# A change to a kernel

A Trainium2 kernel in raw Bass. Each change is traced through the code before it is run; then its result is given, and at the end why.

## The inputs

From the reference program:

~~~python
kernel_name = 'mk_gnn_ffn_d1_gnn_r16_01e7d6'
~~~

The reference program's inputs, by name, type and shape:

~~~text
x: float32 [625, 512]
src: int32 [10625]
dst: int32 [10625]
L0_gnn_eps: float32 []
L0_gnn_W1: float32 [512, 1024]
L0_gnn_b1: float32 [1024]
L0_gnn_g1: float32 [1024]
L0_gnn_be1: float32 [1024]
L0_gnn_W2: float32 [1024, 512]
L0_gnn_b2: float32 [512]
L0_gnn_g2: float32 [512]
L0_gnn_be2: float32 [512]
L0_ffn_Wr: float32 [512, 64]
L0_ffn_sWg: float32 [2, 512, 512]
L0_ffn_sWu: float32 [2, 512, 512]
L0_ffn_sWd: float32 [2, 512, 512]
L0_ffn_Wg: float32 [64, 512, 512]
L0_ffn_Wu: float32 [64, 512, 512]
L0_ffn_Wd: float32 [64, 512, 512]
~~~

## The kernel

This version passes the check below. Parts that the changes do not touch are left out, as marked.

~~~python
import concourse.bass as bass
from concourse import mybir
from contextlib import ExitStack
f32 = mybir.dt.float32
f32r = mybir.dt.float32r
bf16 = mybir.dt.bfloat16
i16 = mybir.dt.int16
i32 = mybir.dt.int32
u32 = mybir.dt.uint32
ALU = mybir.AluOpType
ACT = mybir.ActivationFunctionType
AX = mybir.AxisListType
def gnn_moe_kernel(nc, x_in, src_in, dst_in, eps_in, W1, b1, g1, be1, W2, b2, g2, be2,
                   Wr, sWg, sWu, sWd, Wg, Wu, Wd, out):
    N, D = x_in.shape
    NE = src_in.shape[0]
    H = W1.shape[1]
    E = Wg.shape[0]
    NS = sWg.shape[0]
    TOPK = 6
    EPS = 1e-5
    P = 125
    T = N // P
    C = NE // P
    assert N == T * P and NE == C * P and D == 512 and H == 2 * D and E == 64
    KD = D // 128
    KH = H // 128
    U = 11
    CP = -(-C // U) * U
    HALF = 314
    NP = 2 * HALF
    CAP = 88
    TILES = -(-N // CAP)
    ROWS = TILES * CAP
    DUMMY = N
    TAB = DUMMY + CAP
    MAXOV = 128
    NR = 9
    NSH = NS * T
    ITEM0 = 4 + 3 * NS
    ITEMS = ITEM0 + 3 * E
    ctx = ExitStack()
    with ctx:
        base = [-(-nc.sbuf_base // 64) * 64]
        def region(size):
            at = base[0]
            base[0] = at + -(-size // 64) * 64
            assert base[0] <= nc.sbuf_usable_end, base[0]
            return at
        class Region:
            def __init__(self, size):
                self.start, self.end = region(size), 0
                self.end = base[0]
                self.at = self.start
            def rewind(self):
                self.at = self.start
            def place(self, name, shape, dt):
                n = mybir.dt.size(dt)
                for s in shape[1:]:
                    n *= s
                t = nc.alloc_sbuf_tensor_at(name, shape, dt, offset=self.at)
                self.at += -(-n // 32) * 32
                assert self.at <= self.end, (name, self.at - self.end)
                return t
        rMisc = Region(11136)
# ... lines 66 to 71 left out
        rOh = Region(CP * N * 2)
# ... lines 73 to 79 left out
        before = m("before", [P, P], bf16)
# ... lines 81 to 92 left out
        after = m("after", [C, 1], f32)
# ... lines 94 to 96 left out
        blen = m("blen", [1, T], f32)
        brow_i = m("brow_i", [1, 3 * T], i32)
        dcol = m("dcol", [P, CP], f32)
        scol = m("scol", [P, CP], f32)
        st6 = m("st6", [128, T, 6], f32)
        mv = m("mv", [128, T, 2], f32)
        veps = m("veps", [128, T], f32)
        vroot = m("vroot", [128, T], f32)
        rstd = m("rstd", [128, T], f32)
        vtmp = m("vtmp", [128, T], f32)
        marks = m("marks", [1, T + 2], f32)
        bscale = m("bscale", [128, KH + KD], f32)
        bshift = m("bshift", [128, KH + KD], f32)
        ovrow = m("ovrow", [1, 2 * MAXOV + 1], i32)
        lidx = m("lidx", [CAP, 1], i32)
        gidx = [m(f"gidx{i}", [CAP, 1], i32) for i in range(2)]
        sidx = [m(f"sidx{i}", [CAP, 1], i32) for i in range(2)]
        wr_f = m("wr_f", [128, KD, E], f32)
        wr_hi = m("wr_hi", [128, KD, E], f32r)
        wr_lo = m("wr_lo", [128, KD, E], f32r)
        x_sb = rX.place("x_sb", [P, T, D], f32)
        h0 = rH0.place("h0", [P, T, D], f32)
        rH0.rewind()
        xn = rH0.place("xn", [P, T, D], f32)
        rH0.rewind()
        raw7 = rH0.place("raw7", [128, KD, 512], f32)
        aT = [rAT.place(f"aT{i}", [P, T, P], f32) for i in range(2)]
        ablk = rAT.place("ablk", [P, N], f32)
        rAT.rewind()
        raw8 = rAT.place("raw8", [128, KD, 512], f32)
        rAT.rewind()
        lpre = rAT.place("lpre", [E, ROWS, 2], f32)
        rAT.rewind()
        zb = rAT.place("zb", [128, 2, NP], f32)
        rAT.rewind()
        z2 = rAT.place("z2", [128, KD, NP], f32)
        rAT.rewind()
        ohk = rAT.place("ohk", [P, TOPK, T, E], bf16)
# ... lines 135 to 138 left out
        rHT.rewind()
        xnT_hi = rHT.place("xnT_hi", [128, KD, NP], f32r)
        xnT_lo = rHT.place("xnT_lo", [128, KD, NP], f32r)
        raw = [rRaw.place(f"raw{i}", [128, KD, 512], f32) for i in range(2)]
        win = rWin.place("win", [P, CP, P], bf16)
        rWin.rewind()
        r1_hi = rWin.place("r1_hi", [128, KH, NP], f32r)
        rWin.rewind()
        hs = [rWin.place(f"hs{i}", [128, D], f32) for i in range(2)]
        ysb = [rWin.place(f"ysb{i}", [CAP, D], f32) for i in range(2)]
        hTj_hi = rWin.place("hTj_hi", [128, KD, 128], f32r)
        hTj_lo = rWin.place("hTj_lo", [128, KD, 128], f32r)
        raw6 = rWin.place("raw6", [128, KD, 512], f32)
        oh = rOh.place("oh", [P, CP, N], bf16)
        rOh.rewind()
        raw += [rOh.place(f"raw{i}", [128, KD, 512], f32) for i in range(2, 6)]
        raw += [raw6, raw7, raw8]
        wt_hi = [rOh.place(f"wt_hi{i}", [128, KD, 512], f32r) for i in range(3)]
        wt_lo = [rOh.place(f"wt_lo{i}", [128, KD, 512], f32r) for i in range(3)]
        tail = rOh.at
        r1_lo = rOh.place("r1_lo", [128, KH, NP], f32r)
        rOh.at = tail
        xg = [rOh.place(f"xg{i}", [CAP, D], f32) for i in range(2)]
        xT_hi = [rOh.place(f"xT_hi{i}", [128, KD, CAP], f32r) for i in range(2)]
        xT_lo = [rOh.place(f"xT_lo{i}", [128, KD, CAP], f32r) for i in range(2)]
        lgT = rOh.place("lgT", [E, NP], f32)
        prob = rOh.place("prob", [P, T, E], f32)
        maskb = rOh.place("maskb", [P, T, E], bf16)
        slotv = rOh.place("slotv", [P, T, E], f32)
        top8 = rOh.place("top8", [P, T, 8], f32)
        top8i = rOh.place("top8i", [P, T, 8], u32)
        top8f = rOh.place("top8f", [P, T, 8], f32)
        psum1 = rOh.place("psum1", [P, 5, T], f32)
        dest = rOh.place("dest", [P, TOPK, T], f32)
        dest_i = rOh.place("dest_i", [P, TOPK * T], i32)
        pair = rOh.place("pair", [P, TOPK * T, 2], f32)
        extra = rOh.place("extra", [128, E], f32)
        incl = rOh.place("incl", [128, E], f32)
        one64 = rOh.place("one64", [128, E], f32)
        cmp64 = rOh.place("cmp64", [128, E], f32)
        prod64 = rOh.place("prod64", [128, E], f32)
        ocol = rOh.place("ocol", [128, 6], f32)
        idx_sb = rOh.place("idx_sb", [CAP, E], i32)
        gate_sb = rOh.place("gate_sb", [CAP, E], f32)
# ... lines 183 to 191 left out
        ps = ctx.enter_context(nc.psum_tensor("ps", [128, 8, 512], f32))
        x_tab = nc.dram_tensor("x_tab", [TAB, D], f32, kind="Internal").ap()
        out_tab = nc.dram_tensor("out_tab", [TAB, D], f32, kind="Internal").ap()
        slots = nc.dram_tensor("slots", [E * ROWS, 2], f32, kind="Internal").ap()
        def sem(name):
            return ctx.enter_context(nc.semaphore(name))
        s_edges, s_x, s_vec, s_eps, s_wr = (sem(n) for n in
                                            ("edges_in", "x_in", "vectors_in", "eps_in", "router_in"))
        s_raw = [sem(f"raw_in{i}") for i in range(NR)]
        s_pre = sem("prefilled")
        s_cst = sem("constants")
        s_v = sem("vector_step")
        s_a = sem("scalar_step")
        s_edgef, s_edgeT, s_bnd, s_bndT, s_bmx, s_bmxT, s_brow = (sem(n) for n in (
            "edges_float", "edges_T", "bounds", "bounds_T", "bounds_max", "bounds_row_T", "block_rows"))
        s_vecT, s_oh, s_win, s_adj, s_atc, s_at, s_h0 = (sem(n) for n in (
            "vectors_T", "onehot_src", "windows", "adjacency", "aT_copied", "aT_ready", "h0_ready"))
        s_ac, s_aT = sem("A_copied"), sem("A_transposed")
        s_agg, s_hhiT, s_hT = (sem(n) for n in ("aggregated", "hT_hi_ready", "hT_ready"))
        s_var, s_root = sem("variance"), sem("root")
        s_z, s_zc, s_sc, s_r, s_rhi, s_rlo = (sem(n) for n in (
            "z_product", "z_copied", "bn_scale", "relu_done", "relu_hi", "relu_lo"))
        s_h2T, s_x1 = sem("h2_T"), sem("x1_piece")
        s_xn, s_xnp, s_xnhi, s_xnlo = sem("xn_tile"), sem("xn_T"), sem("xnT_hi"), sem("xnT_lo")
        s_xtab, s_lgT, s_lgTc, s_lg = sem("x_tab_out"), sem("logits_T"), sem("logits_T_copied"), sem("logits")
        s_nmx, s_exp, s_mask, s_pos, s_dest = (sem(n) for n in ("neg_max", "exps", "mask", "positions", "dest"))
        s_sct, s_lst, s_lstT, s_idx = (sem(n) for n in ("slots_out", "slots_in", "slots_T", "index_ready"))
        s_ovc, s_ovT, s_ov = sem("extra_cols"), sem("extra_T"), sem("extra_ready")
        s_acc = sem("base_sum")
        s_hi, s_lo = sem("weights_hi"), sem("weights_lo")
        s_g, s_u, s_th, s_d, s_tx = (sem(n) for n in ("gate_product", "up_product", "h_T", "down_product", "x_T"))
        s_silu, s_mul, s_hhi, s_hlo, s_y = (sem(n) for n in ("silu_done", "h_done", "h_hi", "h_lo", "y_ready"))
        s_xg = [sem(f"x_gathered{i}") for i in range(2)]
        s_xhi, s_xlo = sem("x_hi"), sem("x_lo")
        s_col = sem("index_column")
        s_go = sem("indirect_let_through")
        s_tab, s_scat, s_lc, s_li, s_out = (sem(n) for n in (
            "out_tab_base", "y_added", "extra_slots_in", "extra_index", "out_done"))
        W1v = W1.rearrange("(k p) n -> p k n", p=128)
        W2v = W2.rearrange("(k p) n -> p k n", p=128)
        first = [W1v[:, :, 0:512], W1v[:, :, 512:1024], W2v[:, 0:KD, :], W2v[:, KD:KH, :]]
        for s in range(NS):
            first += [w[s].rearrange("(k p) n -> p k n", p=128) for w in (sWg, sWu, sWd)]
        experts = [w.rearrange("e (k p) n -> e p k n", p=128) for w in (Wg, Wu, Wd)]
        G_, U_, D_ = 1, 2, 0
        PAIRS = (E - 2) // 2
        SIX = 6
        ROUNDS = (E - 4) // SIX
        assert 3 * SIX % NR == 0 and SIX % 2 == 0 and ROUNDS * SIX == E - 4
        uses = [len([i for i in range(ITEMS) if i % NR == s]) for s in range(NR)]
        def item_of(r, j):
            return ITEM0 + 3 * j - 1 + r
        def slot_of(r, j):
            return item_of(r, j) % NR
        def count_of(r, j, i=None):
            first_round = 16 * (item_of(r, j) // NR + 1)
            return first_round if i is None else i * (16 * 3 * SIX // NR) + first_round
# ... lines 249 to 271 left out
            def load_step(j, c):
                for r in range(3):
                    slot = slot_of(r, c)
                    sp.wait_ge(s_lo, item_of(r, j) - NR + 1)
                    sp.dma_start(raw[slot][:], experts[r][j if r < 2 else j - 1]).then_inc(s_raw[slot], 16)
# ... lines 277 to 295 left out
        def _(pool):
# ... lines 297 to 321 left out
            g.memset(ones_b[:], 1.0).then_inc(s_cst, 1)
            pool.wait_ge(s_xn, T)
            g.dma_start(x_tab[0:N, :].rearrange("(t p) d -> p t d", p=P), xn[:]).then_inc(s_xtab, 16)
            pool.wait_ge(s_z, KH + KD)
# ... lines 326 to 339 left out
            def gather(j, h, copies):
                g.tensor_copy(gidx[h][:], idx_sb[:, bass.ds(j, 1)]).then_inc(s_col, 1)
                pool.wait_ge(s_col, copies)
                pool.sem_inc(s_go, 1)
                g.indirect_dma_start(out=xg[h][:], out_offset=None, in_=x_tab,
                                     in_offset=bass.IndirectOffsetOnAxis(ap=gidx[h][:].bitcast(u32), axis=0)
                                     ).then_inc(s_xg[h], 16)
            def scatter(j, h, copies):
                g.tensor_copy(sidx[h][:], idx_sb[:, bass.ds(j, 1)]).then_inc(s_col, 1)
                pool.wait_ge(s_col, copies)
                pool.wait_ge(s_y, j + (NSH + 1))
                if not isinstance(j, int) or j >= 1:
                    pool.wait_ge(s_scat, j * 16)
                pool.sem_inc(s_go, 1)
                g.indirect_dma_start(out=out_tab, out_offset=bass.IndirectOffsetOnAxis(ap=sidx[h][:].bitcast(u32), axis=0),
                                     in_=ysb[h][:], in_offset=None, compute_op=ALU.add).then_inc(s_scat, 16)
# ... lines 356 to 379 left out
            with pool.If(total > 0):
                with pool.Fori(0, total) as o:
                    at = pool.value_load(ovrow[0:1, bass.ds(o + MAXOV, 1)], min_val=0, max_val=E * ROWS - CAP)
                    g.dma_start(lcol[:], slots[bass.ds(at, CAP), :]).then_inc(s_lc, 16)
                    pool.wait_ge(s_li, o + 1)
                    pool.sem_inc(s_go, 1)
                    g.indirect_dma_start(out=xg[0][:], out_offset=None, in_=x_tab,
                                         in_offset=bass.IndirectOffsetOnAxis(ap=lidx[:, 0:1].bitcast(u32), axis=0)
                                         ).then_inc(s_xg[0], 16)
                    pool.wait_ge(s_y, o + (NSH + E + 1))
                    pool.sem_inc(s_go, 1)
                    g.indirect_dma_start(out=out_tab, out_offset=bass.IndirectOffsetOnAxis(ap=lidx[:, 0:1].bitcast(u32), axis=0),
                                         in_=ysb[0][:], in_offset=None, compute_op=ALU.add).then_inc(s_scat, 16)
                    pool.wait_ge(s_scat, o * 16 + 16 * (E + 1))
        @block.scalar
        def _(act):
            sc = nc.scalar
            at = 0
            for v, k in ((b1, KH), (g1, KH), (be1, KH), (b2, KD), (g2, KD), (be2, KD)):
                act.dma_start(vrows[at:at + k, :], v.rearrange("(k p) -> k p", p=128)).then_inc(s_vec, 16)
                at += k
            act.dma_start(eps_sb[:], eps_in).then_inc(s_eps, 16)
            act.dma_start(wr_f[:], Wr.rearrange("(k p) e -> p k e", p=128)).then_inc(s_wr, 16)
            act.wait_ge(s_wr, 16)
            sc.activation(wr_hi[:], wr_f[:], ACT.Copy).then_inc(s_hi, 1)
            def split_hi(slot, use, buf):
                act.wait_ge(s_raw[slot], use)
                sc.activation(wt_hi[buf][:], raw[slot][:], ACT.Copy).then_inc(s_hi, 1)
            def a_copy(b):
                act.wait_ge(s_adj, b + 1)
                if b == 0:
                    act.wait_ge(s_pre, 48)
                else:
                    act.wait_ge(s_aT, b)
                q = 2 * (b % 2)
                sc.activation(ablk[:, 0:4 * P], ps[0:P, q, 0:4 * P], ACT.Copy).then_inc(s_ac, 1)
                sc.activation(ablk[:, 4 * P:N], ps[0:P, q + 1, 0:P], ACT.Copy).then_inc(s_ac, 1)
            def at_copy(b):
                act.wait_ge(s_aT, b + 1)
                if b >= 2:
                    act.wait_ge(s_agg, b - 1)
                sc.activation(aT[b % 2][:, 0:4, :], ps[0:P, 4, 0:4 * P].rearrange("p (s n) -> p s n", s=4),
                              ACT.Copy).then_inc(s_atc, 1)
                sc.activation(aT[b % 2][:, 4, :], ps[0:P, 7, 0:P], ACT.Copy).then_inc(s_atc, 1)
            def agg_hi(b):
                act.wait_ge(s_agg, b + 1)
                sc.activation(hT_hi[:, :, b * P:(b + 1) * P],
                              ps[:, 5, 0:KD * P].rearrange("p (k n) -> p k n", k=KD), ACT.Copy).then_inc(s_hhiT, 1)
            a_copy(0)
            for b in range(1, T):
                a_copy(b)
                at_copy(b - 1)
                if b == 1:
                    act.wait_ge(s_var, 1)
                    sc.activation(vroot[0:P, :], veps[0:P, :], ACT.Sqrt).then_inc(s_root, 1)
                if b >= 2:
                    agg_hi(b - 2)
# ... lines 437 to 442 left out
            def z_copy(i, dst, bias):
                act.wait_ge(s_z, i + 1)
                q = 2 * (i % 2)
                sc.activation(dst.rearrange("p (h n) -> p h n", h=2), ps[:, q:q + 2, 0:HALF], ACT.Identity,
                              bias=vcols[:, bias:bias + 1]).then_inc(s_zc, 1)
            act.wait_ge(s_vecT, 2)
            act.wait_ge(s_at, T)
            act.wait_ge(s_agg, T)
            z_copy(0, zb[:, 0, :], 0)
            for f in range(KH):
                act.wait_ge(s_var, 2 + f)
                sc.activation(vroot[:, 0:1], veps[:, 0:1], ACT.Sqrt).then_inc(s_root, 1)
                if f + 1 < KH:
                    if f >= 1:
                        act.wait_ge(s_rlo, f)
                    z_copy(f + 1, zb[:, (f + 1) % 2, :], f + 1)
                act.wait_ge(s_sc, f + 1)
                sc.activation(zb[:, f % 2, :], zb[:, f % 2, :], ACT.Relu, bias=bshift[:, f:f + 1],
                              scale=bscale[:, f:f + 1]).then_inc(s_r, 1)
                act.wait_ge(s_r, f + 1)
                sc.activation(r1_hi[:, f, :], zb[:, f % 2, :], ACT.Copy).then_inc(s_rhi, 1)
                if f == 4:
                    act.wait_ge(s_z, 4)
                    split_hi(3, 16, 0)
            act.wait_ge(s_z, KH)
            split_hi(4, 16, G_)
            act.wait_ge(s_rlo, KH)
            z_copy(KH, z2[:, 0, :], 3 * KH)
            for d in range(KD):
                i = KH + d
                act.wait_ge(s_var, 2 + i)
                sc.activation(vroot[:, 0:1], veps[:, 0:1], ACT.Sqrt).then_inc(s_root, 1)
                if d + 1 < KD:
                    z_copy(i + 1, z2[:, d + 1, :], 3 * KH + d + 1)
                act.wait_ge(s_sc, i + 1)
                sc.activation(z2[:, d, :], z2[:, d, :], ACT.Relu, bias=bshift[:, i:i + 1],
                              scale=bscale[:, i:i + 1]).then_inc(s_r, 1)
            split_hi(5, 16, U_)
            split_hi(6, 16, D_)
            act.wait_ge(s_var, 2 + KH + KD)
            sc.activation(vroot[0:P, :], veps[0:P, :], ACT.Sqrt).then_inc(s_root, 1)
            for t in range(T):
                act.wait_ge(s_xnp, t + 1)
                sc.activation(xnT_hi[:, :, t * P:(t + 1) * P],
                              ps[:, t % 2, 0:KD * P].rearrange("p (k n) -> p k n", k=KD), ACT.Copy).then_inc(s_xnhi, 1)
            act.wait_ge(s_lgT, 1)
            sc.activation(lgT[:].rearrange("p (h n) -> p h n", h=2), ps[0:E, 2:4, 0:HALF], ACT.Copy).then_inc(s_lgTc, 1)
            act.wait_ge(s_nmx, 1)
            for t in range(T):
                sc.activation(prob[:, t, :], ps[0:P, 4, t * E:(t + 1) * E], ACT.Exp, bias=psum1[:, 0, t:t + 1],
                              accum_out=psum1[:, 1, t:t + 1]).then_inc(s_exp, 1)
            def silu(J, h, m_):
                act.wait_ge(s_g, J + 1)
                if not isinstance(J, int) or J >= 2:
                    act.wait_ge(s_th, J - 1)
                sc.activation(hs[h][0:m_, :], ps[0:m_, 0, :], ACT.Silu).then_inc(s_silu, 1)
            def h_hi(J, m_):
                act.wait_ge(s_th, J + 1)
                if not isinstance(J, int) or J >= 1:
                    act.wait_ge(s_d, J)
                sc.activation(hTj_hi[:, :, 0:m_], ps[:, 3, 0:KD * m_].rearrange("p (k n) -> p k n", k=KD),
                              ACT.Copy).then_inc(s_hhi, 1)
            for q in range(NSH):
                silu(q, q % 2, P)
                if q == T - 1:
# ... lines 508 to 521 left out
            def x_hi(j, h):
                act.wait_ge(s_tx, j + 1)
                if not isinstance(j, int) or j >= 2:
                    act.wait_ge(s_u, j + (NSH - 1))
                sc.activation(xT_hi[h][:], ps[:, 5, 0:KD * CAP].rearrange("p (k n) -> p k n", k=KD),
                              ACT.Copy).then_inc(s_xhi, 1)
            def y_copy(j, h, gate):
                act.wait_ge(s_d, j + (NSH + 1))
                if not isinstance(j, int) or j >= 2:
                    act.wait_ge(s_scat, j * 16 - 16)
                sc.activation(ysb[h][:], ps[0:CAP, 2, :], ACT.Copy, scale=gate).then_inc(s_y, 1)
            x_hi(0, 0)
            h_hi(NSH - 1, P)
            def step(j, c, i=None):
                J = j + NSH
# ... lines 537 to 562 left out
            with act.If(total > 0):
                with act.Fori(0, total) as o:
                    for r, buf in enumerate((G_, U_, D_)):
                        act.wait_ge(s_raw[r], o * 16 + 16 * (uses[r] + 1))
                        act.wait_ge(s_d, o + (NSH + E))
                        sc.activation(wt_hi[buf][:], raw[r][:], ACT.Copy).then_inc(s_hi, 1)
                    x_hi(o + E, 0)
                    silu(o + (NSH + E), 0, CAP)
# ... lines 571 to 574 left out
        def _(dve):
            v = nc.vector
            n_v = [0]
            def link(ins):
                n_v[0] += 1
                ins.then_inc(s_v, 1)
                dve.wait_ge(s_v, n_v[0])
# ... lines 582 to 589 left out
            v.tensor_reduce(cmin[:], dstf[:], axis=AX.X, op=ALU.min)
            link(v.tensor_reduce(cmax[:], dstf[:], axis=AX.X, op=ALU.max))
            dve.wait_ge(s_cst, 7)
            link(v.tensor_scalar(touch[:], blk_hi[0:C, :], cmin[:], None, ALU.is_gt))
# ... lines 594 to 601 left out
            def sources(a, b):
                for c in range(a, b):
                    v.tensor_scalar(oh[:, c, :], iota16[0:P, :], scol[:, c:c + 1], None, ALU.is_equal).then_inc(s_oh, 1)
            FIRST = 2
            sources(0, 9)
            dve.wait_ge(s_bndT, 1)
            v.tensor_reduce(bmax[:], ps[0:2 * T, 7, 0:C], axis=AX.X, op=ALU.max).then_inc(s_bmx, 1)
            sources(9, FIRST * U)
            dve.wait_ge(s_bmxT, 1)
            link(v.tensor_scalar(brow[:, 0:T], ps[0:1, 7, 128:128 + T], -1.0, float(C), ALU.mult, ALU.add))
            link(v.tensor_scalar(brow[:, 0:T], brow[:, 0:T], float(C - 1), None, ALU.min))
            link(v.tensor_tensor(blen[:], ps[0:1, 7, 128 + T:128 + 2 * T], brow[:, 0:T], ALU.subtract))
            link(v.tensor_tensor(cnt_cmp[:], blen[:].unsqueeze(2).broadcast_to([1, T, CP // U]),
                                 steps[:].unsqueeze(1).broadcast_to([1, T, CP // U]), ALU.is_gt))
            link(v.tensor_reduce(brow[:, T:2 * T], cnt_cmp[:], axis=AX.X, op=ALU.add))
            link(v.tensor_scalar(brow[:, T:2 * T], brow[:, T:2 * T], 1.0, None, ALU.max))
            link(v.tensor_scalar(blen[:], brow[:, T:2 * T], float(-U), float(CP), ALU.mult, ALU.add))
            link(v.tensor_tensor(brow[:, 0:T], brow[:, 0:T], blen[:], ALU.min))
# ... lines 620 to 623 left out
            link(v.tensor_reduce(brow[:, 2 * T:3 * T], cnt_cmp[:], axis=AX.X, op=ALU.add))
            link(v.tensor_scalar(brow[:, 2 * T:3 * T], brow[:, 2 * T:3 * T], float(FIRST), None, ALU.max))
            for b in range(2 * T + 1, 3 * T):
                link(v.tensor_tensor(brow[:, b:b + 1], brow[:, b:b + 1], brow[:, b - 1:b], ALU.max))
            v.tensor_copy(brow_i[:], brow[:]).then_inc(s_brow, 1)
            dve.wait_ge(s_brow, 1)
            def more_sources(b):
                made = FIRST if b == 0 else dve.value_load(brow_i[0:1, 2 * T + b - 1:2 * T + b],
                                                           min_val=FIRST, max_val=CP // U)
                want = dve.value_load(brow_i[0:1, 2 * T + b:2 * T + b + 1], min_val=FIRST, max_val=CP // U)
                with dve.If(want > made):
                    with dve.Fori(0, want - made) as i:
                        for u in range(U):
                            c = nc.s_assert_within((i + made) * U + u, u, CP - U + u,
                                                   skip_runtime_bounds_check_because="groups made <= CP / U")
                            v.tensor_scalar(oh[:, bass.ds(c, 1), :].rearrange("p a n -> p (a n)"), iota16[0:P, :],
                                            scol[:, bass.ds(c, 1)], None, ALU.is_equal).then_inc(s_oh, 1)
            def windows(b):
                lo = dve.value_load(brow_i[0:1, b:b + 1], min_val=0, max_val=C - 1)
                n = dve.value_load(brow_i[0:1, T + b:T + b + 1], min_val=1, max_val=CP // U)
                if b >= 1:
                    dve.wait_ge(s_adj, b)
                with dve.Fori(0, n) as i:
                    c = nc.s_assert_within(lo + i * U, 0, CP - U,
                                           skip_runtime_bounds_check_because="lo + U n <= CP")
                    v.tensor_tensor(win[:, bass.ds(i * U, U), :],
                                    iota16[0:P, b * P:(b + 1) * P].unsqueeze(1).broadcast_to([P, U, P]),
                                    dcol[:, bass.ds(c, U)].unsqueeze(2).broadcast_to([P, U, P]),
                                    ALU.is_equal).then_inc(s_win, 1)
            def newton(n, m_):
                link(v.reciprocal(rstd[0:m_, 0:n], vroot[0:m_, 0:n]))
                link(v.tensor_tensor(vtmp[0:m_, 0:n], rstd[0:m_, 0:n], rstd[0:m_, 0:n], ALU.mult))
                link(v.tensor_tensor(vtmp[0:m_, 0:n], vtmp[0:m_, 0:n], veps[0:m_, 0:n], ALU.mult))
                link(v.tensor_scalar(vtmp[0:m_, 0:n], vtmp[0:m_, 0:n], -0.5, 1.5, ALU.mult, ALU.add))
                link(v.tensor_tensor(rstd[0:m_, 0:n], rstd[0:m_, 0:n], vtmp[0:m_, 0:n], ALU.mult))
            def layernorm(dst, src, roots, done):
# ... lines 660 to 664 left out
                link(v.memset(marks[:, T:T + 1], 0.0))
                v.tensor_scalar(veps[0:P, :], mv[0:P, :, 1], EPS, None, ALU.add).then_inc(s_var, 1)
                dve.wait_ge(s_root, roots)
                newton(T, P)
                for t in range(T):
                    v.tensor_scalar(dst[:, t, :], src[:, t, :], mv[0:P, t, 0:1], rstd[0:P, t:t + 1],
                                    ALU.subtract, ALU.mult).then_inc(done, 1)
            windows(0)
            more_sources(0)
            more_sources(1)
            windows(1)
            more_sources(2)
            windows(2)
            dve.wait_ge(s_x, 16)
            layernorm(h0, x_sb, 1, s_h0)
            dve.wait_ge(s_vecT, 2)
            v.tensor_copy(vcols[:], ps[:, 6, 256:256 + 3 * (KH + KD)])
            link(v.tensor_scalar(eps1[:], ps[0:P, 6, 300:301], 1.0, None, ALU.add))
            dve.wait_ge(s_hi, 1)
            v.tensor_tensor(wr_lo[:], wr_f[:], wr_hi[:].bitcast(f32), ALU.subtract).then_inc(s_vecT, 1)
            def at_diag(b):
                dve.wait_ge(s_atc, 2 * b + 2)
                sl = aT[b % 2][:, b, :]
                v.scalar_tensor_tensor(sl, ident[0:P, 0:P], eps1[:], sl, ALU.mult, ALU.add).then_inc(s_at, 1)
            def agg_lo(b):
                dve.wait_ge(s_hhiT, b + 1)
                v.tensor_tensor(hT_lo[:, :, b * P:(b + 1) * P],
                                ps[:, 5, 0:KD * P].rearrange("p (k n) -> p k n", k=KD),
                                hT_hi[:, :, b * P:(b + 1) * P].bitcast(f32), ALU.subtract).then_inc(s_hT, 1)
            def split_lo(slot, i, buf):
                dve.wait_ge(s_hi, i + 2)
                v.tensor_tensor(wt_lo[buf][:], raw[slot][:], wt_hi[buf][:].bitcast(f32),
                                ALU.subtract).then_inc(s_lo, 1)
            dve.wait_ge(s_pre, 48)
            v.memset(hT_hi[:, :, N:NP].bitcast(f32), 0.0)
            v.memset(hT_lo[:, :, N:NP].bitcast(f32), 0.0)
            for b in range(2, T):
                if b >= 3:
                    more_sources(b)
                    windows(b)
                at_diag(b - 2)
                if b >= 3:
                    agg_lo(b - 3)
            v.tensor_tensor(x_sb[:], x_sb[:], h0[:], ALU.add).then_inc(s_v, 1)
            n_v[0] += 1
            at_diag(T - 2)
            agg_lo(T - 3)
            at_diag(T - 1)
            split_lo(0, 0, 0)
# ... lines 714 to 717 left out
            def bn_stats_of(z, i):
                dve.wait_ge(s_zc, i + 1)
                v.bn_stats(st6[:, 0, :], z[:, 0:HALF])
                link(v.bn_stats(st6[:, 1, :], z[:, HALF:N]))
                link(v.bn_aggr(mv[:, 0, :], st6[:, 0:2, :].rearrange("p a b -> p (a b)")))
                v.tensor_scalar(veps[:, 0:1], mv[:, 0, 1:2], EPS, None, ALU.add).then_inc(s_var, 1)
            def bn_scale(i, gam, bet):
                dve.wait_ge(s_root, i + 2)
                newton(1, 128)
                link(v.tensor_tensor(bscale[:, i:i + 1], rstd[:, 0:1], vcols[:, gam:gam + 1], ALU.mult))
                link(v.tensor_tensor(vtmp[:, 0:1], mv[:, 0, 0:1], bscale[:, i:i + 1], ALU.mult))
                v.tensor_tensor(bshift[:, i:i + 1], vcols[:, bet:bet + 1], vtmp[:, 0:1], ALU.subtract).then_inc(s_sc, 1)
            bn_stats_of(zb[:, 0, :], 0)
            for f in range(KH):
# ... lines 732 to 735 left out
                v.tensor_tensor(r1_lo[:, f, :], zb[:, f % 2, :], r1_hi[:, f, :].bitcast(f32),
                                ALU.subtract).then_inc(s_rlo, 1)
                if f == 4:
                    split_lo(3, 3, 0)
            split_lo(4, 4, G_)
            def x1_piece(d):
                q = 4 + 2 * (d % 2)
                dve.wait_ge(s_h2T, d + 1)
                v.tensor_tensor(x_sb[:, 0:4, d * 128:(d + 1) * 128], x_sb[:, 0:4, d * 128:(d + 1) * 128],
                                ps[0:P, q, :].rearrange("p (t n) -> p t n", t=4), ALU.add)
                v.tensor_tensor(x_sb[:, 4, d * 128:(d + 1) * 128], x_sb[:, 4, d * 128:(d + 1) * 128],
                                ps[0:P, q + 1, 0:128], ALU.add).then_inc(s_x1, 1)
# ... lines 748 to 755 left out
            dve.wait_ge(s_x1, KD)
            layernorm(xn, x_sb, 2 + KH + KD, s_xn)
            split_lo(5, 5, U_)
            v.memset(xnT_hi[:, :, N:NP].bitcast(f32), 0.0)
            v.memset(xnT_lo[:, :, N:NP].bitcast(f32), 0.0)
            for t in range(T):
                dve.wait_ge(s_xnhi, t + 1)
                v.tensor_tensor(xnT_lo[:, :, t * P:(t + 1) * P],
                                ps[:, t % 2, 0:KD * P].rearrange("p (k n) -> p k n", k=KD),
                                xnT_hi[:, :, t * P:(t + 1) * P].bitcast(f32), ALU.subtract).then_inc(s_xnlo, 1)
            dve.wait_ge(s_xn, T)
            v.tensor_tensor(x_sb[:], x_sb[:], xn[:], ALU.add).then_inc(s_acc, 1)
            split_lo(6, 6, D_)
            dve.wait_ge(s_lg, 1)
            link(v.tensor_reduce(psum1[:, 2, :], ps[0:P, 4, 0:T * E].rearrange("p (t e) -> p t e", t=T),
                                 axis=AX.X, op=ALU.max))
            v.tensor_scalar(psum1[:, 0, :], psum1[:, 2, :], -1.0, None, ALU.mult).then_inc(s_nmx, 1)
            def route_top():
# ... lines 774 to 776 left out
                for t in range(T):
                    v.max(top8[:, t, :], prob[:, t, :])
                link(v.memset(marks[:, T:T + 1], 0.0))
                for t in range(T):
# ... lines 781 to 787 left out
            def route_mask():
                dve.wait_ge(s_cst, 16)
                link(v.tensor_tensor(ohk[:], iota64[0:P, :].unsqueeze(1).unsqueeze(1).broadcast_to([P, TOPK, T, E]),
                                     top8f[:, :, 0:TOPK].rearrange("p t k -> p k t").unsqueeze(3)
                                     .broadcast_to([P, TOPK, T, E]), ALU.is_equal))
                with nc.allow_low_precision(reason="sums of zeros and at most a single one"):
                    v.tensor_reduce(maskb[:], ohk[:].rearrange("p k t e -> p t e k"), axis=AX.X,
                                    op=ALU.add).then_inc(s_mask, 1)
            def route_dest():
                dve.wait_ge(s_pos, 1)
                link(v.tensor_tensor(slotv[:], ps[0:P, 6, 0:T * E].rearrange("p (t e) -> p t e", t=T),
                                     rowoff[0:P, :].unsqueeze(1).broadcast_to([P, T, E]), ALU.add))
                for k in range(TOPK):
                    v.tensor_tensor(prod[:, k, :, :], ohk[:, k, :, :], slotv[:], ALU.mult)
                link(v.memset(marks[:, T:T + 1], 0.0))
                link(v.tensor_reduce(dest[:], prod[:], axis=AX.X, op=ALU.add))
                v.tensor_copy(dest_i[:], dest[:].rearrange("p k t -> p (k t)")).then_inc(s_dest, 1)
# ... lines 805 to 820 left out
            def route_rows():
                dve.wait_ge(s_ovT, 1)
                v.tensor_copy(ovrow[:, 0:2 * MAXOV], ps[0:1, 4, 0:2 * MAXOV])
                link(v.tensor_copy(ovrow[:, 2 * MAXOV:2 * MAXOV + 1], incl[0:1, E - 1:E]))
                v.memset(marks[:, T + 1:T + 2], 0.0).then_inc(s_ov, 1)
            def route_index():
                dve.wait_ge(s_lstT, 1)
                link(v.tensor_copy(gate_sb[:], ps[0:CAP, 4, E:2 * E]))
                v.tensor_copy(idx_sb[:], ps[0:CAP, 4, 0:E]).then_inc(s_idx, 1)
            def mult(J, h, m_):
                dve.wait_ge(s_silu, J + 1)
                dve.wait_ge(s_u, J + 1)
                v.tensor_tensor(hs[h][0:m_, :], hs[h][0:m_, :], ps[0:m_, 1, :], ALU.mult).then_inc(s_mul, 1)
            def h_lo(J, m_):
                dve.wait_ge(s_hhi, J + 1)
                v.tensor_tensor(hTj_lo[:, :, 0:m_], ps[:, 3, 0:KD * m_].rearrange("p (k n) -> p k n", k=KD),
                                hTj_hi[:, :, 0:m_].bitcast(f32), ALU.subtract).then_inc(s_hlo, 1)
            def y_add(q):
                dve.wait_ge(s_d, q + 1)
                if q == 0:
                    dve.wait_ge(s_acc, 1)
                if q >= T:
                    dve.wait_ge(s_y, q - T + 1)
                v.tensor_tensor(x_sb[:, q % T, :], x_sb[:, q % T, :], ps[0:P, 2, :], ALU.add).then_inc(s_y, 1)
# ... lines 845 to 861 left out
            def x_lo(j, h):
                dve.wait_ge(s_xhi, j + 1)
                v.tensor_tensor(xT_lo[h][:], ps[:, 5, 0:KD * CAP].rearrange("p (k n) -> p k n", k=KD),
                                xT_hi[h][:].bitcast(f32), ALU.subtract).then_inc(s_xlo, 1)
            x_lo(0, 0)
            split_lo((ITEM0 + 1) % NR, ITEM0 + 1, U_)
            h_lo(NSH - 1, P)
            y_add(NSH - 1)
            def step(j, c):
                J = j + NSH
# ... lines 872 to 902 left out
        def _(pe):
# ... lines 904 to 906 left out
            t_.transpose(ps[0:P, 6, 0:C], dstf[:], ident[0:C, 0:C])
            t_.transpose(ps[0:P, 6, C:2 * C], srcf[:], ident[0:C, 0:C]).then_inc(s_edgeT, 1)
            pe.wait_ge(s_bnd, 2)
            t_.transpose(ps[0:2 * T, 7, 0:C], bounds[:], ident[0:C, 0:C]).then_inc(s_bndT, 1)
            pe.wait_ge(s_bmx, 1)
            t_.transpose(ps[0:1, 7, 128:128 + 2 * T], bmax[:], ident[0:2 * T, 0:2 * T]).then_inc(s_bmxT, 1)
            NV = 3 * (KH + KD)
            pe.wait_ge(s_vec, 96)
            pe.wait_ge(s_eps, 16)
            pe.wait_ge(s_oh, 1)
            t_.transpose(ps[:, 6, 256:256 + NV], vrows[:], ident[0:NV, 0:NV]).then_inc(s_vecT, 1)
            t_.matmul(ps[0:P, 6, 300:301], ones_row[:], eps_sb[:], start=True, stop=True).then_inc(s_vecT, 1)
            pe.wait_ge(s_brow, 1)
            before_b = [0]
            def adjacency(b):
# ... lines 922 to 930 left out
                for o, c0, c1 in outs:
                    t_.matmul(o, zero_b[:], oh[:, 0, c0:c1], start=True, stop=False)
                with pe.Fori(0, n) as i:
                    pe.wait_ge(s_win, i + before_b[0] + 1)
                    for u in range(U):
                        c = nc.s_assert_within(lo + i * U + u, u, CP - U + u,
                                               skip_runtime_bounds_check_because="lo + U n <= CP")
                        for o, c0, c1 in outs:
                            t_.matmul(o, win[:, i * U + u, :], oh[:, c, c0:c1], start=False, stop=False)
                for o, c0, c1 in outs:
                    last = t_.matmul(o, zero_b[:], oh[:, 0, c0:c1], start=False, stop=True)
                last.then_inc(s_adj, 1)
                before_b[0] = before_b[0] + n
            def a_transpose(b):
                pe.wait_ge(s_ac, 2 * b + 2)
                if b >= 1:
                    pe.wait_ge(s_atc, 2 * b)
                for s in range(T):
                    o = ps[0:P, 4, s * P:(s + 1) * P] if s < 4 else ps[0:P, 7, 0:P]
                    last = t_.transpose(o, ablk[:, s * P:(s + 1) * P], ident[0:P, 0:P])
                last.then_inc(s_aT, 1)
            def aggregate(b):
                pe.wait_ge(s_at, b + 1)
                pe.wait_ge(s_h0, T)
                if b >= 1:
                    pe.wait_ge(s_hT, b)
                for d in range(KD):
                    for s in range(T):
                        last = t_.matmul(ps[:, 5, d * P:(d + 1) * P], h0[:, s, d * 128:(d + 1) * 128],
                                         aT[b % 2][:, s, :], start=(s == 0), stop=(s == T - 1))
                last.then_inc(s_agg, 1)
            for b in range(T):
                adjacency(b)
# ... lines 964 to 969 left out
            aggregate(T - 1)
            def split_product(outs, terms, relu=False):
                n = len(terms)
                for k, (ah, al, bh, bl) in enumerate(terms):
                    if relu:
                        pe.wait_ge(s_rlo, k + 1)
                        if k == KD:
                            pe.wait_ge(s_lo, 4)
                    for p_, (a, b) in enumerate(((ah, bh), (ah, bl), (al, bh))):
                        for o, r in zip(outs, b):
                            last = t_.matmul(o, a, r, start=(k == 0 and p_ == 0), stop=(k == n - 1 and p_ == 2))
                return last
            def halves(t, k):
                return [t[:, k, 0:HALF], t[:, k, HALF:NP]]
            for f in range(KH):
                buf = f // 4
# ... lines 986 to 991 left out
                col = (f % 4) * 128
                split_product([ps[:, q, 0:HALF], ps[:, q + 1, 0:HALF]],
                              [(wt_hi[buf][:, k, col:col + 128], wt_lo[buf][:, k, col:col + 128],
                                halves(hT_hi, k), halves(hT_lo, k)) for k in range(KD)]).then_inc(s_z, 1)
            def h2_transpose(d):
                q = 4 + 2 * (d % 2)
                pe.wait_ge(s_r, KH + d + 1)
                if d >= 2:
                    pe.wait_ge(s_x1, d - 1)
                for t in range(T):
                    last = t_.transpose(ps[0:P, q + t // 4, (t % 4) * 128:(t % 4 + 1) * 128],
                                        z2[:, d, t * P:(t + 1) * P], ident[:])
                last.then_inc(s_h2T, 1)
            for d in range(KD):
                i = KH + d
                if d == 0:
                    pe.wait_ge(s_lo, 3)
                pe.wait_ge(s_zc, i - 1)
                q = 2 * (i % 2)
                col = d * 128
                split_product([ps[:, q, 0:HALF], ps[:, q + 1, 0:HALF]],
                              [(wt_hi[2 if k < KD else 0][:, k % KD, col:col + 128],
                                wt_lo[2 if k < KD else 0][:, k % KD, col:col + 128],
                                halves(r1_hi, k), halves(r1_lo, k)) for k in range(KH)],
                              relu=(d == 0)).then_inc(s_z, 1)
                if d >= 1:
                    h2_transpose(d - 1)
            h2_transpose(KD - 1)
            pe.wait_ge(s_zc, KH + KD)
            for t in range(T):
                pe.wait_ge(s_xn, t + 1)
                if t >= 2:
                    pe.wait_ge(s_xnlo, t - 1)
                for k in range(KD):
                    last = t_.transpose(ps[:, t % 2, k * P:(k + 1) * P], xn[:, t, k * 128:(k + 1) * 128],
                                        ident[0:P, 0:P])
                last.then_inc(s_xnp, 1)
            pe.wait_ge(s_xnlo, T)
            pe.wait_ge(s_x1, KD)
            pe.wait_ge(s_vecT, 3)
            split_product([ps[0:E, 2, 0:HALF], ps[0:E, 3, 0:HALF]],
                          [(wr_hi[:, k, :], wr_lo[:, k, :], halves(xnT_hi, k), halves(xnT_lo, k))
                           for k in range(KD)]).then_inc(s_lgT, 1)
            pe.wait_ge(s_lgTc, 1)
            for t in range(T):
                last = t_.transpose(ps[0:P, 4, t * E:(t + 1) * E], lgT[:, t * P:(t + 1) * P], ident[0:E, 0:E])
            last.then_inc(s_lg, 1)
            def product(bank, m_, lhi, llo, buf, done):
                split_product([ps[0:m_, bank, :]],
                              [(lhi(k), llo(k), [wt_hi[buf][:, k, :]], [wt_lo[buf][:, k, :]])
                               for k in range(KD)]).then_inc(done, 1)
            def gate(J, m_, lhi, llo):
                if not isinstance(J, int) or J >= 1:
                    pe.wait_ge(s_silu, J)
                product(0, m_, lhi, llo, G_, s_g)
            def up(J, m_, lhi, llo):
                if not isinstance(J, int) or J >= 1:
                    pe.wait_ge(s_mul, J)
                product(1, m_, lhi, llo, U_, s_u)
            def h_transpose(J, h, m_):
                pe.wait_ge(s_mul, J + 1)
                if not isinstance(J, int) or J >= 1:
                    pe.wait_ge(s_hlo, J)
                for k in range(KD):
                    last = t_.transpose(ps[:, 3, k * m_:(k + 1) * m_], hs[h][0:m_, k * 128:(k + 1) * 128],
                                        ident[0:m_, 0:m_])
                last.then_inc(s_th, 1)
            def down(J, m_):
                pe.wait_ge(s_hlo, J + 1)
                if not isinstance(J, int) or J >= 1:
                    pe.wait_ge(s_y, J)
                product(2, m_, lambda k: hTj_hi[:, k, 0:m_], lambda k: hTj_lo[:, k, 0:m_], D_, s_d)
            def positions():
                pe.wait_ge(s_mask, 1)
                for t in range(T):
                    for s in range(t + 1):
                        last = t_.matmul(ps[0:P, 6, t * E:(t + 1) * E], before[:] if s == t else ones_b[:, 0:P],
                                         maskb[:, s, :], start=(s == 0), stop=(s == t))
                for s in range(T):
                    last = t_.matmul(ps[:, 7, 0:E], ones_b[:], maskb[:, s, :], start=(s == 0), stop=(s == T - 1))
                last.then_inc(s_pos, 1)
            def extra_rows():
                pe.wait_ge(s_ovc, 1)
                pe.wait_ge(s_exp, T)
                for r in range(2):
                    last = t_.transpose(ps[0:1, 4, r * MAXOV:(r + 1) * MAXOV], ocol[:, r:r + 1], ident[:])
                last.then_inc(s_ovT, 1)
            def list_columns():
                pe.wait_ge(s_lst, 16)
                pe.wait_ge(s_ov, 1)
                for r in range(2):
                    last = t_.transpose(ps[0:CAP, 4, r * E:(r + 1) * E], ltile[:, :, r], ident[0:E, 0:E])
                last.then_inc(s_lstT, 1)
            def x_transpose(j, h, use):
                pe.wait_ge(s_xg[h], use)
                if not isinstance(j, int) or j >= 1:
                    pe.wait_ge(s_xlo, j)
                for k in range(KD):
                    last = t_.transpose(ps[:, 5, k * CAP:(k + 1) * CAP], xg[h][:, k * 128:(k + 1) * 128],
                                        ident[0:CAP, 0:CAP])
                last.then_inc(s_tx, 1)
            for q in range(NSH):
                n0 = (q % T) * P
                lhi = lambda k: xnT_hi[:, k, n0:n0 + P]
                llo = lambda k: xnT_lo[:, k, n0:n0 + P]
                if q == 0:
                    pe.wait_ge(s_lo, 5)
                if q == T:
                    pe.wait_ge(s_lo, 8)
                gate(q, P, lhi, llo)
                if q >= 1:
                    h_transpose(q - 1, (q - 1) % 2, P)
                if q == 0:
                    pe.wait_ge(s_lo, 6)
                if q == T:
                    pe.wait_ge(s_lo, 9)
                up(q, P, lhi, llo)
                if q >= 1:
                    if q == 1:
                        pe.wait_ge(s_lo, 7)
                    if q == T + 1:
                        pe.wait_ge(s_lo, 10)
                    down(q - 1, P)
                if q == 1:
                    positions()
# ... lines 1117 to 1123 left out
            def step(j, h, hn, xuse, first_=False, last_=False):
                J = j + NSH
# ... lines 1126 to 1169 left out
_INS = ['x', 'src', 'dst', 'L0_gnn_eps', 'L0_gnn_W1', 'L0_gnn_b1', 'L0_gnn_g1', 'L0_gnn_be1', 'L0_gnn_W2',
        'L0_gnn_b2', 'L0_gnn_g2', 'L0_gnn_be2', 'L0_ffn_Wr', 'L0_ffn_sWg', 'L0_ffn_sWu', 'L0_ffn_sWd',
        'L0_ffn_Wg', 'L0_ffn_Wu', 'L0_ffn_Wd']
def kernel(**inputs):
# ... lines 1174 to 1179 left out
    for name in _INS:
# ... lines 1181 to 1184 left out
        args.append(nc.dram_tensor(f"in_{name}", a.shape, _mybir.dt.from_np(a.dtype), kind="ExternalInput").ap())
    n, d = inputs['x'].shape
    args.append(nc.dram_tensor("out_0", (n, d), _mybir.dt.float32, kind="ExternalOutput").ap())
# ... lines 1188 to 1191 left out
~~~

## The check

Each version is built for the chip and then run in the instruction-level simulator with its race detector on. The run must end, and the outputs must be finite and agree with the reference within bounds. A version can fail by a data race, a semaphore race, a deadlock, NaN or inf, wrong values, a read of memory that it has not written, or a refusal by the build. The simulator fills memory that was never written with NaN and refuses most reads of bytes that still belong to an earlier tile.

## Change 1, to the kernel above

~~~diff
--- before.py
+++ after.py
@@ -28,6 +28,7 @@
     U = 11
     CP = -(-C // U) * U
     HALF = 314
+    LG = (313, 312)
     NP = 2 * HALF
     CAP = 88
     TILES = -(-N // CAP)
@@ -112,8 +113,6 @@
         gidx = [m(f"gidx{i}", [CAP, 1], i32) for i in range(2)]
         sidx = [m(f"sidx{i}", [CAP, 1], i32) for i in range(2)]
         wr_f = m("wr_f", [128, KD, E], f32)
-        wr_hi = m("wr_hi", [128, KD, E], f32r)
-        wr_lo = m("wr_lo", [128, KD, E], f32r)
         x_sb = rX.place("x_sb", [P, T, D], f32)
         h0 = rH0.place("h0", [P, T, D], f32)
         rH0.rewind()
@@ -158,9 +157,13 @@
         tail = rOh.at
         r1_lo = rOh.place("r1_lo", [128, KH, NP], f32r)
         rOh.at = tail
+        xnT_f = rOh.place("xnT_f", [128, KD, N], f32)
+        past = rOh.at
+        rOh.at = tail
         xg = [rOh.place(f"xg{i}", [CAP, D], f32) for i in range(2)]
         xT_hi = [rOh.place(f"xT_hi{i}", [128, KD, CAP], f32r) for i in range(2)]
         xT_lo = [rOh.place(f"xT_lo{i}", [128, KD, CAP], f32r) for i in range(2)]
+        rOh.at = max(rOh.at, past)
         lgT = rOh.place("lgT", [E, NP], f32)
         prob = rOh.place("prob", [P, T, E], f32)
         maskb = rOh.place("maskb", [P, T, E], bf16)
@@ -212,7 +215,7 @@
         s_z, s_zc, s_sc, s_r, s_rhi, s_rlo = (sem(n) for n in (
             "z_product", "z_copied", "bn_scale", "relu_done", "relu_hi", "relu_lo"))
         s_h2T, s_x1 = sem("h2_T"), sem("x1_piece")
-        s_xn, s_xnp, s_xnhi, s_xnlo = sem("xn_tile"), sem("xn_T"), sem("xnT_hi"), sem("xnT_lo")
+        s_xnf, s_xn, s_xnp, s_xnhi, s_xnlo = sem("xnT_copied"), sem("xn_tile"), sem("xn_T"), sem("xnT_hi"), sem("xnT_lo")
         s_xtab, s_lgT, s_lgTc, s_lg = sem("x_tab_out"), sem("logits_T"), sem("logits_T_copied"), sem("logits")
         s_nmx, s_exp, s_mask, s_pos, s_dest = (sem(n) for n in ("neg_max", "exps", "mask", "positions", "dest"))
         s_sct, s_lst, s_lstT, s_idx = (sem(n) for n in ("slots_out", "slots_in", "slots_T", "index_ready"))
@@ -400,8 +403,6 @@
                 at += k
             act.dma_start(eps_sb[:], eps_in).then_inc(s_eps, 16)
             act.dma_start(wr_f[:], Wr.rearrange("(k p) e -> p k e", p=128)).then_inc(s_wr, 16)
-            act.wait_ge(s_wr, 16)
-            sc.activation(wr_hi[:], wr_f[:], ACT.Copy).then_inc(s_hi, 1)
             def split_hi(slot, use, buf):
                 act.wait_ge(s_raw[slot], use)
                 sc.activation(wt_hi[buf][:], raw[slot][:], ACT.Copy).then_inc(s_hi, 1)
@@ -483,10 +484,14 @@
             sc.activation(vroot[0:P, :], veps[0:P, :], ACT.Sqrt).then_inc(s_root, 1)
             for t in range(T):
                 act.wait_ge(s_xnp, t + 1)
+                sc.activation(xnT_f[:, :, t * P:(t + 1) * P],
+                              ps[:, t % 2, 0:KD * P].rearrange("p (k n) -> p k n", k=KD), ACT.Copy).then_inc(s_xnf, 1)
                 sc.activation(xnT_hi[:, :, t * P:(t + 1) * P],
                               ps[:, t % 2, 0:KD * P].rearrange("p (k n) -> p k n", k=KD), ACT.Copy).then_inc(s_xnhi, 1)
             act.wait_ge(s_lgT, 1)
-            sc.activation(lgT[:].rearrange("p (h n) -> p h n", h=2), ps[0:E, 2:4, 0:HALF], ACT.Copy).then_inc(s_lgTc, 1)
+            for h in range(2):
+                sc.activation(lgT[:, h * LG[0]:h * LG[0] + LG[h]], ps[h * E:(h + 1) * E, 2 + h, 0:LG[h]],
+                              ACT.Copy).then_inc(s_lgTc, 1)
             act.wait_ge(s_nmx, 1)
             for t in range(T):
                 sc.activation(prob[:, t, :], ps[0:P, 4, t * E:(t + 1) * E], ACT.Exp, bias=psum1[:, 0, t:t + 1],
@@ -680,8 +685,6 @@
             dve.wait_ge(s_vecT, 2)
             v.tensor_copy(vcols[:], ps[:, 6, 256:256 + 3 * (KH + KD)])
             link(v.tensor_scalar(eps1[:], ps[0:P, 6, 300:301], 1.0, None, ALU.add))
-            dve.wait_ge(s_hi, 1)
-            v.tensor_tensor(wr_lo[:], wr_f[:], wr_hi[:].bitcast(f32), ALU.subtract).then_inc(s_vecT, 1)
             def at_diag(b):
                 dve.wait_ge(s_atc, 2 * b + 2)
                 sl = aT[b % 2][:, b, :]
@@ -692,7 +695,7 @@
                                 ps[:, 5, 0:KD * P].rearrange("p (k n) -> p k n", k=KD),
                                 hT_hi[:, :, b * P:(b + 1) * P].bitcast(f32), ALU.subtract).then_inc(s_hT, 1)
             def split_lo(slot, i, buf):
-                dve.wait_ge(s_hi, i + 2)
+                dve.wait_ge(s_hi, i + 1)
                 v.tensor_tensor(wt_lo[buf][:], raw[slot][:], wt_hi[buf][:].bitcast(f32),
                                 ALU.subtract).then_inc(s_lo, 1)
             dve.wait_ge(s_pre, 48)
@@ -1021,18 +1024,21 @@
             for t in range(T):
                 pe.wait_ge(s_xn, t + 1)
                 if t >= 2:
+                    pe.wait_ge(s_xnf, t - 1)
                     pe.wait_ge(s_xnlo, t - 1)
                 for k in range(KD):
                     last = t_.transpose(ps[:, t % 2, k * P:(k + 1) * P], xn[:, t, k * 128:(k + 1) * 128],
                                         ident[0:P, 0:P])
                 last.then_inc(s_xnp, 1)
-            pe.wait_ge(s_xnlo, T)
+            pe.wait_ge(s_xnf, T)
             pe.wait_ge(s_x1, KD)
-            pe.wait_ge(s_vecT, 3)
-            split_product([ps[0:E, 2, 0:HALF], ps[0:E, 3, 0:HALF]],
-                          [(wr_hi[:, k, :], wr_lo[:, k, :], halves(xnT_hi, k), halves(xnT_lo, k))
-                           for k in range(KD)]).then_inc(s_lgT, 1)
-            pe.wait_ge(s_lgTc, 1)
+            pe.wait_ge(s_wr, 16)
+            for k in range(KD):
+                for h in range(2):
+                    last = t_.matmul(ps[h * E:(h + 1) * E, 2 + h, 0:LG[h]], wr_f[:, k, :],
+                                     xnT_f[:, k, h * LG[0]:h * LG[0] + LG[h]], start=(k == 0), stop=(k == KD - 1))
+            last.then_inc(s_lgT, 1)
+            pe.wait_ge(s_lgTc, 2)
             for t in range(T):
                 last = t_.transpose(ps[0:P, 4, t * E:(t + 1) * E], lgT[:, t * P:(t + 1) * P], ident[0:E, 0:E])
             last.then_inc(s_lg, 1)
@@ -1095,6 +1101,7 @@
                 lhi = lambda k: xnT_hi[:, k, n0:n0 + P]
                 llo = lambda k: xnT_lo[:, k, n0:n0 + P]
                 if q == 0:
+                    pe.wait_ge(s_xnlo, T)
                     pe.wait_ge(s_lo, 5)
                 if q == T:
                     pe.wait_ge(s_lo, 8)
~~~

### Trace

**Step 1. The hunks.**
- `LG = (313, 312)`: column counts of two halves of N = 5·125 = 625.
- `wr_hi`, `wr_lo` leave rMisc.
- `xnT_f` [128, 4, 625] f32 is placed in rOh at `tail`, over `r1_lo`, `xg`, `xT_hi`, `xT_lo`; `past` pushes `lgT` and later tiles.
- New semaphore `s_xnf`.
- ACT: the wait on `s_wr` and the `wr_hi` copy go; one copy per tile into `xnT_f` is added; the `lgT` copy becomes two.
- DVE: `s_hi` wait and `wr_lo` subtraction go, with the third `s_vecT` increment; `split_lo` waits `i + 1`.
- PE: extra `s_xnf` wait; logits become eight f32 matmuls into banks 2 and 3; `s_lgTc` waits 2; the `s_xnlo` T wait moves to q == 0.

**Step 2. Space and overlay in rOh.** `xnT_f` takes 4·625·4 = 10000 bytes, placed as 10016. The overlaid `xg`, `xT_hi`, `xT_lo` take 4096 + 2816 + 2816 = 9728. So `rOh.at = max(rOh.at, past)` moves later tiles by 288 bytes, a multiple of 32. `r1_lo` alone takes 8·628·4 = 20096 from the same `tail` and fits. Some placements are left out, so the full total cannot be formed; the growth is 288 bytes.

**Step 3. Who else uses the bytes of `xnT_f`?** Before it: `r1_lo` (and `oh`). ACT's first write follows `act.wait_ge(s_xnp, t + 1)`, whose increment is on a PE transpose issued after every second-layer product; PE also passed `pe.wait_ge(s_zc, KH + KD)`, which ACT reaches only after `s_z` = 12. MATMULs complete in program order, as the Trainium skill's TensorE page states. The DVE writes of `r1_lo` were waited by `act.wait_ge(s_rlo, KH)`. After it: `xg` is filled by a gather using `idx_sb`, made by `route_index` after the list, which comes from probabilities, which come from `s_lg`, behind the logits matmuls. `x_hi(0, 0)` waits for `s_tx`, later still. `lgT` starts at or after `past`, so ACT's copy into it does not touch `xnT_f`. The overlay is ordered on both sides.

**Step 4. Does every byte read from `xnT_f` get written?** ACT writes columns 0:125, 125:250, ..., 500:625 for all four k. PE reads 0:313 at h = 0 and 313:625 at h = 1. The last column is 624, with no pad read. `pe.wait_ge(s_xnf, T)` asks 5, and five increments are given.

**Step 5. Banks 0 and 1 in the xn loop.** t = 0 and t = 1 write banks 0 and 1, with earlier z data already read (`s_zc` = 12). At t = 2 PE waits `s_xnf` ≥ 1 and `s_xnlo` ≥ 1; the DVE subtraction itself waits `s_xnhi` ≥ 1, so all three readers of bank 0 are finished. At t = 4 both waits ask 3. Can ACT and DVE collide on a bank? DVE reads bank t % 2 after `s_xnhi` t + 1, when ACT has finished both copies there; ACT comes back to that bank only for t + 2, which needs PE's transpose behind `s_xnlo` ≥ t + 1. ACT meanwhile holds the other bank.

**Step 6. The moved `s_xnlo` wait.** Without it, PE enters the logits while DVE may still read banks 0 and 1. The logits write banks 2 and 3; the `lgT` transposes write bank 4. The next writer of bank 0 is `gate(0)`, after `pe.wait_ge(s_xnlo, T)` in `if q == 0:`. `up(0)` in bank 1 follows it. The same line also precedes the first read of `xnT_hi` and `xnT_lo` by `lhi` and `llo`. The moved wait covers every consumer printed.

**Step 7. Is the new matmul legal?** lhsT is `wr_f[:, k, :]`, [128, 64] f32; rhs is [128, 313] or [128, 312] f32, contiguous columns. Types match. Output h = 1 is `ps[64:128, 3, 0:312]`: start partition 64 is one of the legal 0/32/64/96 column positions on the TensorE page, and 64 + 64 = 128. One bank holds 512 f32, so 313 fits. Each half accumulates in its own bank with start at k = 0 and stop at k = 3, so the interleaving 0, 1, 0, 1 clears nothing of the other group. Builder treatment of an f32 matmul at a column position is not printed; this remains a residual risk. Values: plain f32 on exact f32 copies replaces a three-term split, so precision does not fall through the visible code.

**Step 8. Banks 2 and 3 before and after.** The earlier tenants are z products, evacuated by `s_zc` = 12. `s_lgT` rides on the last matmul (k = 3, h = 1), and program-order completion covers h = 0. ACT then reads `ps[0:64, 2, 0:313]` into columns 0:313 and `ps[64:128, 3, 0:312]` into 313:625, destination partitions 0:64. Input and output starting at different quadrants: the Trainium skill does not say ScalarE forbids it, and both starts are quadrant boundaries with 64 rows. Each copy increments `s_lgTc`; PE waits 2. Transposes read `lgT` columns 0:625, all written. Bank 4's former `h2_transpose` data is behind `pe.wait_ge(s_x1, KD)`.

**Step 9. `s_hi` renumbering.** Before, `wr_hi` was increment 1 and item i was i + 2. Now item 0 is increment 1, item i is i + 1. `split_lo(3, 3, 0)` asks 4 after ACT's `split_hi(3, 16, 0)`; `split_lo(6, 6, D_)` asks 7, and ACT makes that increment before its xn loop. Could a direct wait on `s_hi` remain in a left-out part, such as step or the overflow loop? The lines are left out; the printed waits all go through `split_lo`.

**Step 10. Removed waits.** `s_wr` 16 now stands on PE before `wr_f` is read; one DMA feeds that semaphore. `s_vecT` now stops at 2, and printed waits ask 2 (ACT, DVE). Did the removed DVE subtraction publish `vcols` to ACT? ACT waits `s_at` T, made by DVE after `link(... eps1 ...)`; DVE is a strict FIFO and `z_copy` comes after that wait, so `vcols` does not depend on the removed line. ACT's dropped `s_wr` wait held nothing else: `a_copy(0)` has its own `s_adj` and `s_pre` waits. No cycle appears: DVE's loop needs ACT, ACT needs PE transposes, PE needs `s_xnf` and `s_xnlo` of two tiles back.

**Step 11. Weighing.** No printed line yields a fault. The riskiest new access is the write of `xnT_f` over `r1_lo`, closed by `act.wait_ge(s_xnp, t + 1)`; the early logits beside DVE reads are closed by the moved `pe.wait_ge(s_xnlo, T)`. Residual risks are an unseen `s_hi` count and the builder's view of an f32 matmul at partition 64. The forecast is that the version will pass.

Verdict before the run: it passes the check (chance of passing: 80 in 100).

### Result

The version passed the check. It also gave the right result on a Trainium2 chip.

## Why change 1 passed

A near version failed with a data race:

~~~text
PsumBankConflict: PSUM bank conflict (core 0): PE WRITE(ps) and the earlier DVE READ(ps) both use PSUM bank 0, partitions 0-31, and nothing orders them: the earlier instruction is DVE instruction #367 and engine PE is only synchronized with DVE instructions through #365.
Prior Instruction I-2966 : DVE TensorTensor wait:S[xnT_hi]>=5 out=[dt.float32r@xnT_lo_109_set+500:[[2512, 128], [628, 4], [1, 125]]] in=[dt.float32@ps_set:[[4096, 128], [1, 500]], dt.float32@xnT_hi_108_set+500:[[2512, 128], [628, 4], [1, 125]]] op=AluOpType.subtract  update:S[xnT_lo]++1
[cut]
~~~

From that version to this one:

~~~diff
--- before.py
+++ after.py
@@ -1102,4 +1102,5 @@
                 llo = lambda k: xnT_lo[:, k, n0:n0 + P]
                 if q == 0:
+                    pe.wait_ge(s_xnlo, T)
                     pe.wait_ge(s_lo, 5)
                 if q == T:
~~~

The easy place to break is the handover of PSUM bank 0 from the normalised-tile transposes to `gate(0)`. The change replaces `pe.wait_ge(s_xnlo, T)` before the logits by `pe.wait_ge(s_xnf, T)`, so PE no longer waits there for DVE's subtractions. The last one, t = 4, reads `ps[:, 0, 0:500]`, since 4 % 2 = 0. The logits write banks 2 and 3 and their transposes bank 4, so they may overlap it. `gate(0)` writes bank 0, and the re-added `pe.wait_ge(s_xnlo, T)` under `if q == 0:` stands before it. It also orders the `xnT_lo` data that `gate(0)` reads.

The near version lacks only that line. Its message names a DVE TensorTensor with `S[xnT_hi]>=5` and offset +500, the t = 4 subtraction, against a PE write in bank 0, likely that of `gate(0)`. PE's last wait on `s_xnlo` in the tile loop asks t - 1 = 3, the t = 2 subtraction. That fits "only synchronized with DVE instructions through #365", two before #367. `pe.wait_ge(s_lo, 5)` cannot help: `split_lo(5, 5, U_)`, the sixth split, already precedes the subtractions on DVE.

The deciding rule is the PSUM page's and the message's: two engines must not access one bank and quadrant at once.

The trace in hindsight. The forecast was right. Step 6 decided it: it found that the logits may overlap DVE's reads of banks 0 and 1 and closed the risk with the moved wait before `gate(0)`; the near version's run confirms that. 

Steps 2, 3 and 9 rested partly on left-out lines: the full space total, the wait before the first gather, and `s_hi` waits in unseen places. The pass settles these for this build and input. It also settles step 7's doubt about the f32 matmul at output partition 64, and step 8's about a ScalarE copy from partitions 64 to 128 into 0 to 64; the chip run supports both.

To carry over. When a change moves or replaces a wait that stood before a product, list every later writer of the PSUM banks whose reads that wait covered, and check that the first such writer still waits for the last of those reads.
